# A change to a kernel

A Trainium2 kernel in raw Bass. Each change is traced through the code before it is run; then its result is given, and at the end why.

## The inputs

From the reference program:

~~~python
kernel_name = 'mk_cond_seq_d2_seqx_r4_2e5cb8'
~~~

The reference program's inputs, by name, type and shape:

~~~text
x: float32 [2, 1024, 256]
cond_2048: float32 [2, 512]
mask_BxS_ff1: float32 [2, 1024]
mask_BxSx1_fk1: float32 [2, 1024, 1]
L0_cond_norm_w: float32 [256]
L0_cond_norm_b: float32 [256]
L0_cond_q_w: float32 [256, 256]
L0_cond_q_b: float32 [256]
L0_cond_k_w: float32 [256, 256]
L0_cond_k_b: float32 [256]
L0_cond_v_w: float32 [256, 256]
L0_cond_v_b: float32 [256]
L0_cond_emb_w: float32 [512, 512]
L0_cond_emb_b: float32 [512]
L0_cond_sb_norm_w: float32 [256]
L0_cond_sb_norm_b: float32 [256]
L0_cond_out_w: float32 [256, 256]
L0_cond_out_b: float32 [256]
L1_cond_ln_w: float32 [256]
L1_cond_ln_b: float32 [256]
L1_cond_Wq: float32 [256, 256]
L1_cond_bq: float32 [256]
L1_cond_Wk: float32 [256, 256]
L1_cond_bk: float32 [256]
L1_cond_Wv: float32 [256, 256]
L1_cond_bv: float32 [256]
L1_cond_W_emb: float32 [512, 512]
L1_cond_b_emb: float32 [512]
L1_cond_ln2_w: float32 [256]
L1_cond_ln2_b: float32 [256]
L1_cond_W_out: float32 [256, 256]
L1_cond_b_out: float32 [256]
~~~

## The kernel

This version passes the check below. Parts that the changes do not touch are left out, as marked.

~~~python
from contextlib import ExitStack
from dataclasses import dataclass
import numpy as np
import concourse.bass as bass
from concourse import mybir
@dataclass(frozen=True)
class Unit:
    bank: object
    ready: object
    ready_at: int
    done: object
    done_at: int
# ... lines 13 to 19 left out
):
    F32, F32R = mybir.dt.float32, mybir.dt.float32r
    ALU, ACT, AX = mybir.AluOpType, mybir.ActivationFunctionType, mybir.AxisListType
    B, T, D = x.shape
    P = 128
    NT = T // P
    KC = D // P
    HALF = 512
    NH = T // HALF
    H0, H1 = 16, 8
    DH0, DH1 = D // H0, D // H1
    GH = 4
    GC = GH * DH0
    HG = H0 // GH
    G = B * HG
    E = cond.shape[1]
    EC = E // P
    EPS = 1e-5
    BIG = 1e6
    PARTS = 2
    PIECES = 3
    TILE = P // 2
    ROW_MASK = PIECES * DH0
    ROW_MAX = ROW_MASK + PARTS
    ROWS = ROW_MAX + PARTS
    SLOTS = 3
    VW = DH0 + 1
    SUBS = G * NH
    STEPS = SUBS * NT
    QT = HALF // P
# ... lines 50 to 54 left out
    COL = dict(zip(names, np.concatenate([[0], np.cumsum(sizes)[:-1]]).astype(int).tolist()))
    LAYERS = 4 * B * NH
    NV, NV0 = sum(sizes), COL["sb_w"]
    ctx = ExitStack()
    with ctx:
        def sb(name, shape, dt=F32):
            return ctx.enter_context(nc.sbuf_tensor(name, shape, dt))
        def sem(name):
            return ctx.enter_context(nc.semaphore(name))
# ... lines 64 to 66 left out
        qs = sb("qs", [P, SLOTS, GH // 2, HALF], F32R)
        ks = sb("ks", [P, HG, GH // 2, T], F32R)
        vp = sb("vp", [P, B, NT, H0, VW])
        prob = sb("prob", [P, 2, GH, HALF])
# ... lines 71 to 75 left out
        wo0 = sb("wo0", [P, KC, D])
# ... lines 77 to 80 left out
        ones = sb("ones", [P, P], F32R)
        blocks = sb("blocks", [P, P])
        vecs = sb("vecs", [NV0, P])
        vecs2 = sb("vecs2", [NV - NV0, P])
# ... lines 85 to 88 left out
        stats = sb("stats", [P, LAYERS, QT, 6])
# ... lines 90 to 108 left out
        qsum = sb("qsum", [P, B, NT, H1, 1])
        rqsum = sb("rqsum", [P, B, NT, H1, 1])
        att = sb("att", [P, B, KC, P])
# ... lines 112 to 115 left out
        TD = NT * D
# ... lines 117 to 122 left out
        mrow = late[:, TD:TD + T]
        braw = late[:, 4 * TD:4 * TD + 3 * D].rearrange("p (r d) -> p r d", d=D)
        bhi = late[:, 4 * TD + 2 * E:4 * TD + 2 * E + 3 * D].rearrange("p (r d) -> p r d", d=D)
        embw = late[:, 0:2 * TD].rearrange("p (l e c) -> p l e c", l=2, e=EC)
        parts = late[:, 2 * TD:4 * TD].rearrange("p (s r n) -> p s r n", s=2, r=PARTS)
        sT = [ctx.enter_context(nc.psum_tensor(f"sT{i}", [P, 2 * HALF], F32)) for i in range(2)]
        single = [ctx.enter_context(nc.psum_tensor(f"bank{i}", [P, HALF], F32)) for i in range(4, 8)]
        B8 = [sT[i // 2][:, (i % 2) * HALF:(i % 2 + 1) * HALF] for i in range(4)] + [t[:, :] for t in single]
# ... lines 131 to 141 stand in the diff
        kinds = [(kind, b, h) for kind in ("in0", "mid0", "in1", "mid1") for b in range(B) for h in range(NH)]
        z_ready = {key: sem("z_%s_%d_%d" % key) for key in kinds}
        silu_ready = {key: sem("silu_%s_%d_%d" % key) for key in kinds if key[0][:3] == "mid"}
        hi_ready, neg_ready, csplit, crow_ready = (sem(n) for n in ("hi_ready", "neg_ready", "csplit", "crow_ready"))
        sT_ready, exp_done, pv_done, yT_ready, rden_ready = (sem(n) for n in ("sT_ready", "exp_done", "pv_done", "yT_ready", "rden_ready"))
        scond_ready, emb_ready, mod_step, mod_ready = (sem(n) for n in ("scond_ready", "emb_ready", "mod_step", "mod_ready"))
        kmax_ready, kexp_ready, rk_ready, qmax_ready, qsub_ready, qexp_ready, qsum_ready, rq_ready = (sem(n) for n in ("kmax_ready", "kexp_ready", "rk_ready", "qmax_ready", "qsub_ready", "qexp_ready", "qsum_ready", "rq_ready"))
        pro_ready, pro_act, pro_dve = sem("pro_ready"), sem("pro_act"), sem("pro_dve")
# ... lines 150 to 168 stand in the diff
            spot = 2 * first
            for key in keys:
                while spot in held or (key[0] not in SMALL and spot % 2 == 0):
                    spot += 1
                at[key] = spot
                spot += 1
            return (spot + 1) // 2
        layer_at = {}
        def layer_norm(kind, b, h, first):
            layer_at[kind, b, h] = first
            return put([("T", kind, b, h, kc) for kc in range(KC)], first + 3)
        def layer_end(kind, b, h, first):
            return put([(kind, b, 2 * h + i) for i in range(2)], first)
        def projections(b, h, first):
            first = put([("keys", b, h, kc) for kc in range(KC)], first)
            first = put([("queries", b, 2 * h + i) for i in range(2)], first)
            return put([("values", b, 2 * h + i) for i in range(2)], first)
        last = put([("T", "in0", 1, h, kc) for h in range(NH) for kc in range(KC)], 1)
        last = put([("emb", 0), ("emb", 1)], last)
        last = put([("qk", 1, 0, n) for n in range(NH)], last)
        last = put([("embT", 0), ("embT", 1)], last)
        last = put([("qk", 1, hg, n) for hg in range(1, HG) for n in range(NH)], last)
        last = put([("v", 1, s) for s in range(4)], last)
        for h in range(NH):
            last = layer_norm("mid0", 0, h, NT * HG * (h + 1) + 1)
            last = layer_end("out0", 0, h, last + 1)
            last = layer_norm("in1", 0, h, last)
            last = projections(0, h, last)
            if h == 0:
                put([("qT", 0, h, kc) for kc in range(KC)], last + 1)
        last = put([("kT", 0, i) for i in range(4)], max(last, at["keys", 0, 1, 1] // 2 + 4))
        last = put([("qT", 0, 1, kc) for kc in range(KC)], last)
        last = put([("att", 0, kc) for kc in range(KC)], last)
        last = put([("y1", 0, s) for s in range(4)], last)
        layer_norm("mid1", 0, 0, last)
        last = layer_norm("mid1", 0, 1, last)
        first = layer_end("out1", 0, 0, last + 1)
        first = layer_norm("mid0", 1, 0, max(first - 3, NT * HG * 3 + 1))
        last = layer_end("out1", 0, 1, last + 3)
# ... lines 208 to 243 stand in the diff
        def layer_before(key):
            same = [other for other in LNS[:LN[key]] if other[2] == key[2]]
            return same[-1] if same else None
        pro_first = [("T", "in0", 0, h, kc) for h in range(NH) for kc in range(KC)]
        pro_first += [("qk", 0, hg, n) for hg in range(3) for n in range(NH)]
        pro_rest = [("qk", 0, 3, n) for n in range(NH)] + [("v", 0, s) for s in range(4)]
        pe_beside, dve_beside = [], []
        for i in range(AHEAD):
            pe_beside.append(stream[i])
            if i % 4 == 3 and i // 4 < len(pro_rest):
                pe_beside.append(pro_rest[i // 4])
            if i == MAXES + 3:
                pe_beside.append(("neg", 0))
            dve_beside.append(stream[i])
            if i % 4 == 1 and 1 <= i // 4 <= NH:
                dve_beside.append(pro_rest[i // 4 - 1])
            if i == MAXES + 3:
                dve_beside.append(("neg", 0))
# ... lines 262 to 274 left out
        def dve_layer(kind, h):
            return [("stats", kind, b, h, i) for i in range(QT)] + [("aggr", kind, b, h), ("z", kind, b, h)]
        dve_end = dve_layer("mid0", 1)
        for s in (2, 3):
            dve_end += [("out0", b, s)] + [("stats", "in1", b, 1, 2 * s - QT + i) for i in range(2)]
        dve_end += [("aggr", "in1", b, 1), ("z", "in1", b, 1)] + [("keys", b, 1, kc) for kc in range(KC)] + [("queries", b, s) for s in (2, 3)]
        dve_end += [("qsum", b, 1), ("recips", b)] + [("att", b, kc) for kc in range(KC)]
        dve_end += [("y1", b, 0), ("y1", b, 1)] + dve_layer("mid1", 0) + [("y1", b, 2), ("y1", b, 3)] + dve_layer("mid1", 1)
        dve_end += [("out1", b, s) for s in range(4)]
        unit = {}
        def place(order, banks, ready, on_act, on_dve, done_act, done_dve, taken=None):
            nth = {key: i + 1 for seq in (on_act, on_dve) for i, key in enumerate(seq)}
            held = [None] * len(banks)
            for i, key in enumerate(order):
                j = i % len(banks)
                if taken is not None:
                    j = min(range(len(banks)), key=lambda x: -len(order) if held[x] is None else taken[held[x]])
                former, held[j] = held[j], key
# ... lines 293 to 313 stand in the diff
        def cell(m):
            return m // 4 % 2, m % 2, m // 8, m // 2 % 2
        def where(k):
            s, c = divmod(k, NT)
            return s, c
        def group(s):
            b, hg = s // (HG * NH), s % HG
            return b, s // HG % NH, hg, b * HG + hg
# ... lines 322 to 324 left out
        def loads(eng, name, src, n, dst, base, done):
            at_row = COL[name] - base
            eng.dma_start(dst[at_row:at_row + n, :], src.rearrange("(r p) -> r p", p=P)).then_inc(done, 16)
        @block.sync
        def _(sp):
            pair = NT // 4
            for i in range(4):
                sp.dma_start(xs[:, i * pair:(i + 1) * pair, :], tiles(x)[:, i * pair:(i + 1) * pair, :]).then_inc(x_in[i], 16)
            for kc in range(KC):
                for side, src in enumerate((q_w, k_w)):
                    sp.dma_start(wqk[:, kc, :, side * GC:(side + 1) * GC],
                                 src[kc * P:(kc + 1) * P, :].rearrange("p (g c) -> p g c", c=GC)).then_inc(wqk_in, 16)
            half = NT // 2
            for i in range(2):
                sp.dma_start(xs[:, NT + i * half:NT + (i + 1) * half, :], tiles(x)[:, NT + i * half:NT + (i + 1) * half, :]).then_inc(x_in[4 + i], 16)
            sp.dma_start(wv0[:, :, :], v_w.rearrange("(k p) c -> p k c", p=P)).then_inc(wv_in, 16)
# ... lines 341 to 376 stand in the diff
                for two in range(2):
                    sp.dma_start(qs[two * TILE + ROW_MAX:two * TILE + ROWS, s % SLOTS, :, :].rearrange("r c n -> r (c n)").bitcast(F32),
                                 crows[two * per:(two + 1) * per, s % 2, :]).then_inc(cmax_in, 16)
            def load_mrow(b):
                if b > 0:
                    last = unit["att", b - 1, KC - 1]
                    sp.wait_ge(last.ready, last.ready_at)
                sp.dma_start(mrow, mask1[b].rearrange("t o -> (t o)").partition_broadcast(P)).then_inc(mrow_in, 16)
            def store(b, half):
                last = unit["out1", b, half * 2 + 1]
                sp.wait_ge(last.done, last.done_at)
# ... lines 388 to 394 stand in the diff
            load_keys(1)
            load_queries(1)
# ... lines 397 to 415 stand in the diff
                    load_max(s + 1)
                if c == 0 and SLOTS <= s + 2 < SUBS:
# ... lines 418 to 430 stand in the diff
            sp.wait_ge(stored, 2 * B * 16)
        @block.gpsimd
        def _(pool):
# ... lines 434 to 440 stand in the diff
            pool.memset(vp[:, :, :, :, DH0:VW].rearrange("p b t h o -> p (b t h) o"), 1.0).then_inc(vone_ready, 1)
            pool.memset(blocks[:, :], 0.0).then_inc(blocks_ready, 1)
            for j in range(P // DH1):
                pool.wait_ge(blocks_ready, 1 + j)
                pool.memset(blocks[j * DH1:(j + 1) * DH1, j * DH1:(j + 1) * DH1], 1.0).then_inc(blocks_ready, 1)
            pool.wait_ge(blocks_ready, 1 + P // DH1)
            def source(kind, b, t):
                if kind == "mid0":
# ... lines 449 to 466 left out
            def add_bias(kind, b, row):
                for h in range(NH):
                    pool.wait_ge(z_ready[kind, b, h], QT)
                pool.tensor_tensor(xs[:, b * NT:(b + 1) * NT, :], xs[:, b * NT:(b + 1) * NT, :],
                                   bias_rows[:, row:row + 1, :].to_broadcast([P, NT, D]), op=ALU.add).then_inc(biased, 1)
            def mask_row(b):
                pool.wait_ge(mrow_in, 16 * (b + 1))
                pool.tensor_scalar(mrow, mrow, 1.0, BIG, op0=ALU.subtract, op1=ALU.mult).then_inc(mrow_ready, 1)
# ... lines 475 to 491 left out
        def _(act):
# ... lines 493 to 501 left out
            def take(key, ending=False):
# ... lines 503 to 515 left out
                if kind == "qexp":
# ... lines 517 to 522 left out
                if kind == "T":
                    name, bb, h, kc = key[1:]
                    scale, bias = mod(name, bb, kc)
                    if name[:3] == "mid" and kc == 0:
                        act.wait_ge(mod_ready, 2)
                    func = ACT.Silu if ending and name[:3] == "mid" else ACT.Identity
                    act.activation(hT[:, kc, h * HALF:(h + 1) * HALF], u.bank, func, scale=scale, bias=bias).then_inc(u.done, 1)
                elif kind == "qk":
                    hg, n = key[2], key[3]
                    g = b * HG + hg
                    if g >= 2 and n == 0:
                        act.wait_ge(parts_out[g % 2], 16 * 5 * (g // 2))
                    act.activation(parts[:, g % 2, 0, n * HALF:(n + 1) * HALF].bitcast(F32R), u.bank, ACT.Identity, bias=col("qk_b", hg)).then_inc(hi_ready, 1)
                elif kind == "v":
                    for i in range(2):
                        t = 2 * key[2] + i
                        last = act.activation(vp[:, b, t, :, 0:DH0], u.bank[:, i * D:(i + 1) * D].rearrange("p (h c) -> p h c", c=DH0), ACT.Copy,
                                              scale=col("mask0", b * NT + t))
                    last.then_inc(u.done, 1)
                elif kind == "emb":
                    act.activation(erow[:, key[1], :], u.bank[0:B, :], ACT.Copy).then_inc(u.done, 1)
                elif kind == "values":
                    for i in range(2):
                        t = 2 * key[2] + i
                        last = act.activation(v1[:, t, :], u.bank[:, i * D:(i + 1) * D], ACT.Copy, scale=col("mask1", b * NT + t))
                    last.then_inc(u.done, 1)
                elif kind == "kT":
                    i = key[2]
                    act.activation(kN[:, 2 * i:2 * i + 2, :].rearrange("p t d -> p (t d)"), u.bank, ACT.Copy).then_inc(u.done, 1)
# ... lines 552 to 577 stand in the diff
            act.wait_ge(cols_ready, 2)
            act.activation(scond[:, :, :], cols[:, COL["cond"]:COL["cond"] + B * EC], ACT.Silu).then_inc(scond_ready, 1)
            for key in pro_rest:
                take(key)
            def exponential(k, u):
                s, c = where(k)
                act.wait_ge(sT_ready, 2 * k + u + 1)
                if u == 0 and k >= 2:
                    act.wait_ge(pv_done, k - 1)
                act.activation(prob[:, c % 2, 2 * u:2 * u + 2, :].rearrange("p j n -> p (j n)"), sT[u][:, :], ACT.Exp).then_inc(exp_done, 1)
            def copy_values(s):
                act.wait_ge(pv_done, NT * (s + 1))
                act.activation(yT[:, s % 2, :], acc, ACT.Copy).then_inc(yT_ready, 1)
# ... lines 591 to 606 stand in the diff
        @block.tensor
        def _(pe):
            def hT_there(kind, b, h):
                key = (kind, b, h)
                if kind[:3] == "mid" and ("T", *key, 0) in whole:
                    pe.wait_ge(silu_ready[key], 1)
                else:
                    last = unit[("T", *key, KC - 1)]
                    pe.wait_ge(last.done, last.done_at)
            def by_rows(o, w, s, row=None):
                last = None
                for i in range(2):
                    tokens = slice((2 * s + i) * P, (2 * s + i + 1) * P)
                    for kc in range(KC):
                        last = pe.matmul(o[:, i * D:(i + 1) * D], hT[:, kc, tokens], w[:, kc, :], start=(kc == 0), stop=(kc == KC - 1 and row is None))
                    if row is not None:
                        last = pe.matmul(o[:, i * D:(i + 1) * D], ones[:, :], brow[:, row, :], start=False, stop=True)
                return last
            def fill(key):
                kind, u = key[0], unit[key]
                o, last = u.bank, None
                if u.former is not None:
                    pe.wait_ge(u.former.done, u.former.done_at)
                if kind == "max":
                    s, m = key[1:]
                    b, n, hg, g = group(s)
# ... lines 633 to 641 stand in the diff
                elif kind == "neg":
                    s = key[1]
                    pe.wait_ge(neg_ready, s + 1)
                    last = pe.transpose(o[0:PARTS * GH * QT, 0:P], cpieces[:, s % 2].rearrange("p a r c -> p (a r c)"), ident[:, :])
                elif kind == "y":
# ... lines 647 to 650 left out
                elif kind == "T":
# ... lines 652 to 655 left out
                elif kind == "qk":
                    b, hg, n = key[1:]
                    hT_there("in0", b, n)
                    if b == 0 and hg == 0 and n == 0:
# ... lines 660 to 662 left out
                elif kind == "v":
                    b, s = key[1:]
                    if b == 0 and s == 0:
                        pe.wait_ge(wv_in, 16)
                        pe.wait_ge(brow_ready, 2)
                    last = by_rows(o, wv0, s, 0)
                elif kind == "emb":
                    l = key[1]
                    if l == 0:
                        pe.wait_ge(embw_in, 16 * 2)
# ... lines 673 to 681 left out
                elif kind in ("out0", "out1"):
                    b, s = key[1:]
                    hT_there("mid0" if kind == "out0" else "mid1", b, s // 2)
                    if kind == "out0" and b == 0 and s == 0:
                        pe.wait_ge(wo_in, 16)
# ... lines 687 to 722 left out
            def scores(k, u):
                s, c = where(k)
                b, n, hg, g = group(s)
                if u == 0 and c == 0:
                    pe.wait_ge(cmax_in, 32 * (s + 1))
                if k > 0:
                    pe.wait_ge(exp_done, 2 * (k - 1) + u + 1)
                for two in range(2):
                    rows = slice(two * TILE, two * TILE + ROWS)
                    last = pe.matmul(sT[u][:, two * HALF:(two + 1) * HALF], ks[rows, hg, u, c * P:(c + 1) * P],
                                     qs[rows, s % SLOTS, u, :], start=True, stop=True)
                last.then_inc(sT_ready, 1)
            def values(k):
                s, c = where(k)
                b, n, hg, g = group(s)
                pe.wait_ge(exp_done, 2 * k + 2)
                if c == 0:
                    if s > 0:
                        pe.wait_ge(yT_ready, s)
                    else:
                        pe.wait_ge(acc_ready, 1)
                        pe.wait_ge(vone_ready, 1)
                    done = unit["v", b, 3]
                    pe.wait_ge(done.done, done.done_at)
                for u in range(2):
                    for two in range(2):
                        j = 2 * two + u
                        last = pe.matmul(acc[32 * j:32 * j + VW, :], vp[:, b, c, hg * GH + j, :], prob[:, c % 2, 2 * u + two, :],
                                         start=(c == 0), stop=(c == NT - 1), skip_group_check=True)
                last.then_inc(pv_done, 1)
            pe.wait_ge(vec_in, 16 * 5)
            pe.wait_ge(ident_ready, 2)
            pe.transpose(B8[7][:, 0:NV0], vecs[:, :], ident[0:NV0, 0:NV0]).then_inc(vecT_ready, 1)
            for key in pro_first:
                fill(key)
            pe.wait_ge(vec2_in, 16 * 11)
            pe.wait_ge(cols_ready, 1)
            pe.transpose(B8[7][:, NV0:NV], vecs2[:, :], ident[0:NV - NV0, 0:NV - NV0]).then_inc(vecT_ready, 1)
            pe.wait_ge(cols_ready, 2)
            for key in pe_beside:
                fill(key)
# ... lines 764 to 780 stand in the diff
            pe.wait_ge(exp_done, 2 * STEPS)
            pe.wait_ge(ring_dve, len(dve_order))
            pe.wait_ge(ring_act, len(act_order))
            for key in end_order:
                fill(key)
        @block.vector
        def _(dve):
            counted = []
            def source(kind, b, t):
                if kind == "mid0":
                    return y_all[:, b, t, :]
                return q1[:, t, :] if kind == "mid1" else xs[:, b * NT + t, :]
            def layer_stats(kind, b, h, i):
# ... lines 794 to 796 left out
                else:
                    former = {"mid0": ("y", (b * NH + h) * HG + HG - 1), "in1": ("out0", b, t // 2), "mid1": ("y1", b, t // 2)}[kind]
                    dve.wait_ge(unit[former].done, unit[former].done_at)
                dve.bn_stats(stats[:, L, i, :], source(kind, b, t)).then_inc(stat_ready, 1)
                counted.append((kind, b, h, i))
            def aggregate(kind, b, h):
                L = LN[kind, b, h]
                dve.wait_ge(stat_ready, len(counted))
                for i in range(QT):
                    dve.bn_aggr(mv[:, L, i, :], stats[:, L, i, :]).then_inc(aggr_ready, 1)
# ... lines 807 to 834 left out
            def take(key):
# ... lines 836 to 842 left out
                if kind == "qsum":
                    half = key[2]
                    t0, t1 = half * NT // 2, (half + 1) * NT // 2
                    dve.wait_ge(qexp_ready, 4 * b + 2 * half + 2)
# ... lines 847 to 849 left out
                if kind == "recips":
                    dve.wait_ge(qsum_ready, 2 * b + 2)
                    dve.reciprocal(rqsum[:, b], qsum[:, b]).then_inc(rq_ready, 1)
# ... lines 853 to 858 left out
                if kind == "max":
                    s, m = key[1:]
                    c, two, t, half = cell(m)
                    r = (two * 2 + c) * QT + t
                    dve.tensor_reduce(halfmax[:, s % 2, r, half:half + 1], o, axis=AX.X, op=ALU.max, negate=True).then_inc(u.done, 1)
                    if m == MAXES - 1:
# ... lines 865 to 867 left out
                        both = negmax[:, s % 2, :].rearrange("p (two c) -> p two c", two=2)
                        dve.tensor_copy(cpieces[:, s % 2, :, 0, :].bitcast(F32R), both).then_inc(csplit, 1)
                        dve.wait_ge(csplit, 2 * s + 2)
                        dve.tensor_tensor(cpieces[:, s % 2, :, 1, :].bitcast(F32R), both, cpieces[:, s % 2, :, 0, :], op=ALU.subtract).then_inc(neg_ready, 1)
                elif kind == "neg":
                    s = key[1]
                    if s >= 2:
                        dve.wait_ge(cmax_in, 32 * (s - 1))
                    dve.tensor_copy(crows[:, s % 2, :], o[0:PARTS * GH * QT, 0:P]).then_inc(u.done, 1)
                    dve.wait_ge(u.done, u.done_at)
                    dve.engine_nop().then_inc(crow_ready, 1)
                elif kind == "y":
                    s = key[1]
                    bb, n, hg, g = group(s)
                    src = o.rearrange("p (u c) -> p u c", c=32)
                    dve.reciprocal(rden[:, s % 2, :, :], src[:, :, DH0:DH0 + 1]).then_inc(rden_ready, 1)
                    dve.wait_ge(rden_ready, s + 1)
                    dst = y_all[:, bb, QT * n:QT * (n + 1), hg * GC:(hg + 1) * GC].rearrange("p t (j c) -> p t j c", c=DH0)
                    dve.tensor_tensor(dst, o.rearrange("p (t j c) -> p t j c", t=QT, c=32)[:, :, :, 0:DH0],
                                      rden[:, s % 2, :, :].rearrange("p (t j) o -> p t j o", t=QT).to_broadcast([P, QT, GH, DH0]), op=ALU.mult).then_inc(u.done, 1)
                elif kind == "qk":
                    hg, n = key[2:]
# ... lines 890 to 894 left out
                elif kind == "embT":
                    l = key[1]
                    dve.tensor_tensor(emb[:, l], o[:, 0:2 * KC * B].rearrange("p (o b) -> p o b", b=B), by_col(f"emb_b{l}", 2 * KC), op=ALU.add).then_inc(u.done, 1)
# ... lines 898 to 901 left out
                elif kind in ("out0", "out1"):
                    s = key[2]
                    if s == 0:
                        dve.wait_ge(biased, 1 + b + 2 * int(kind == "out1"))
                    xt = xs[:, b * NT + 2 * s:b * NT + 2 * s + 2, :]
                    dve.tensor_tensor(xt, xt, o.rearrange("p (t d) -> p t d", d=D), op=ALU.add).then_inc(u.done, 1)
                elif kind == "keys":
                    n, kc = key[2:]
                    if kc == 0 and n == 0:
                        dve.wait_ge(mrow_ready, b + 1)
                    c = COL["bk"] + kc
                    dve.scalar_tensor_tensor(out=kE[:, kc, n * HALF:(n + 1) * HALF], in0=o, scalar=cols[:, c:c + 1],
                                             in1=mrow[:, n * HALF:(n + 1) * HALF], op0=ALU.add, op1=ALU.add).then_inc(u.done, 1)
# ... lines 915 to 917 left out
                elif kind == "queries":
# ... lines 919 to 922 left out
                    dve.tensor_tensor(q1[:, 2 * s:2 * s + 2, :].rearrange("p t (h c) -> p (t h) c", c=DH1), heads(o), mx.to_broadcast([P, 2 * H1, DH1]), op=ALU.subtract).then_inc(u.done, 1)
                    dve.wait_ge(u.done, u.done_at)
                    dve.engine_nop().then_inc(qsub_ready, 1)
                elif kind == "att":
                    kc = key[2]
                    if kc == 0:
                        dve.wait_ge(rk_ready, b + 1)
                        dve.wait_ge(blocks_ready, 1 + P // DH1)
                    dve.scalar_tensor_tensor(out=att[:, b, kc, :], in0=o[:, 0:P], scalar=rksum[:, b, kc:kc + 1], in1=blocks[:, :],
                                             op0=ALU.mult, op1=ALU.mult).then_inc(u.done, 1)
                elif kind == "y1":
# ... lines 934 to 936 left out
                    dve.tensor_tensor(q1[:, 2 * s:2 * s + 2, :].rearrange("p t (h c) -> p (t h) c", c=DH1), heads(o),
                                      rqsum[:, b, 2 * s:2 * s + 2].rearrange("p t h o -> p (t h) o").to_broadcast([P, 2 * H1, DH1]), op=ALU.mult).then_inc(u.done, 1)
# ... lines 939 to 951 left out
            dve.tensor_copy(cols[:, 0:NV0], B8[7][:, 0:NV0]).then_inc(cols_ready, 1)
            normalise("in0", 0, 1)
            dve.wait_ge(braw_in, 16 * 6)
            dve.wait_ge(zero_ready, 1)
            dve.tensor_copy(brow[0:1, :, :], braw[0:1, :, :]).then_inc(brow_ready, 1)
            dve.tensor_copy(bhi[32:33, :, :].bitcast(F32R), braw[32:33, :, :]).then_inc(bhi_ready, 1)
            dve.wait_ge(bhi_ready, 1)
            dve.tensor_tensor(brow[32:33, :, :], braw[32:33, :, :], bhi[32:33, :, :], op=ALU.subtract).then_inc(brow_ready, 1)
            for key in pro_first:
                if key[0] == "qk":
                    take(key)
            dve.wait_ge(vecT_ready, 2)
            dve.tensor_copy(cols[:, NV0:NV], B8[7][:, NV0:NV]).then_inc(cols_ready, 1)
            for h in range(NH):
                for i in range(QT):
                    layer_stats("in0", 1, h, i)
# ... lines 968 to 981 stand in the diff
                take(key)
_INS = ["x", "cond_2048", "mask_BxS_ff1", "mask_BxSx1_fk1",
        "L0_cond_norm_w", "L0_cond_norm_b", "L0_cond_q_w", "L0_cond_q_b", "L0_cond_k_w", "L0_cond_k_b", "L0_cond_v_w", "L0_cond_v_b",
        "L0_cond_emb_w", "L0_cond_emb_b", "L0_cond_sb_norm_w", "L0_cond_sb_norm_b", "L0_cond_out_w", "L0_cond_out_b",
        "L1_cond_ln_w", "L1_cond_ln_b", "L1_cond_Wq", "L1_cond_bq", "L1_cond_Wk", "L1_cond_bk", "L1_cond_Wv", "L1_cond_bv",
        "L1_cond_W_emb", "L1_cond_b_emb", "L1_cond_ln2_w", "L1_cond_ln2_b", "L1_cond_W_out", "L1_cond_b_out"]
def kernel(**inputs):
# ... lines 989 to 992 left out
    for name in _INS:
        a = np.ascontiguousarray(inputs[name])
        arrays[f"in_{name}"] = a
        args.append(nc.dram_tensor(f"in_{name}", a.shape, mybir.dt.from_np(a.dtype), kind="ExternalInput").ap())
    shape = arrays["in_x"].shape
    args.append(nc.dram_tensor("out_x", shape, mybir.dt.float32, kind="ExternalOutput").ap())
# ... lines 999 to 1001 left out
~~~

## The check

Each version is built for the chip and then run in the instruction-level simulator with its race detector on. The run must end, and the outputs must be finite and agree with the reference within bounds. A version can fail by a data race, a semaphore race, a deadlock, NaN or inf, wrong values, a read of memory that it has not written, or a refusal by the build. The simulator fills memory that was never written with NaN and refuses most reads of bytes that still belong to an earlier tile. The race detector takes semaphore waits and drains, with what follows from them, as order. Queue order serves between TensorE's matmuls and transposes, except in the row-tile case below; on another engine it does not order a compute instruction's write after an earlier compute instruction's read, whatever the distance. It also counts as data races, when nothing orders them, two engines on one PSUM bank and 32-partition quadrant, reads included; two matmuls from different row tiles of one tiling mode into one bank and quadrant; and two Pool instructions in which different Q7 cores both read or both write the same 16 partitions, the cores being counted from each operand's start partition. A wait on an engine's compute instruction covers its earlier compute instructions. Most reads of SBUF or PSUM bytes last written under another tensor's name are refused, padding included.

## Change 1, to the kernel above

~~~diff
--- before.py
+++ after.py
@@ -131,11 +131,11 @@
         acc = B8[4]
         x_in = [sem(f"x_in{i}") for i in range(6)]
         vec_in, vec2_in, wqk_in, wv_in, row_in, wo_in, m16_in, embw_in, w1_in = (sem(n) for n in ("vec_in", "vec2_in", "wqk_in", "wv_in", "row_in", "wo_in", "m16_in", "embw_in", "w1_in"))
-        mrow_in, mask_out, fill_in, rows_in, braw_in, cmax_in, stored = (sem(n) for n in ("mrow_in", "mask_out", "fill_in", "rows_in", "braw_in", "cmax_in", "stored"))
+        mrow_in, mask_out, rows_in, braw_in, cmax_in, stored = (sem(n) for n in ("mrow_in", "mask_out", "rows_in", "braw_in", "cmax_in", "stored"))
         q_in = [sem(f"q_in{i}") for i in range(SLOTS)]
         k_in = [sem(f"k_in{i}") for i in range(HG)]
         parts_out = [sem(f"parts_out{i}") for i in range(2)]
-        ident_ready, half_ready, ones_ready, zero_ready, bhi_ready, brow_ready, blocks_ready, vone_ready, biased, mrow_ready = (sem(n) for n in ("ident_ready", "half_ready", "ones_ready", "zero_ready", "bhi_ready", "brow_ready", "blocks_ready", "vone_ready", "biased", "mrow_ready"))
+        ident_ready, half_ready, ones_ready, one_ready, zero_ready, bhi_ready, brow_ready, blocks_ready, vone_ready, biased, mrow_ready = (sem(n) for n in ("ident_ready", "half_ready", "ones_ready", "one_ready", "zero_ready", "bhi_ready", "brow_ready", "blocks_ready", "vone_ready", "biased", "mrow_ready"))
         vecT_ready, cols_ready, msplit, mparts_ready, acc_ready = (sem(n) for n in ("vecT_ready", "cols_ready", "msplit", "mparts_ready", "acc_ready"))
         stat_ready, aggr_ready, var_ready, sqrt_ready, pow_ready, shift_ready = (sem(n) for n in ("stat_ready", "aggr_ready", "var_ready", "sqrt_ready", "pow_ready", "shift_ready"))
         pow_first = sem("pow_first")
@@ -150,19 +150,16 @@
         ring_ready, ring_act, ring_dve = sem("ring_ready"), sem("ring_act"), sem("ring_dve")
         end_ready, end_act, end_dve = sem("end_ready"), sem("end_act"), sem("end_dve")
         mask_rows = nc.dram_tensor("mask_rows", [B, PARTS, T], F32, kind="Internal").ap()
-        stack_rows = nc.dram_tensor("stack_rows", [G, 2 * GH, ROW_MAX, T], F32, kind="Internal").ap()
+        stack_rows = nc.dram_tensor("stack_rows", [G, P, PIECES, T], F32, kind="Internal").ap()
         ON_ACT = {"T", "v", "values", "kT", "qT", "emb"}
         stream = [("max", s, m) for s in range(SUBS) for m in range(MAXES)]
         def maxima(k, p):
             at = AHEAD + 4 * k + 2 * p
             return stream[at:at + 2]
-        def later(at, by=1):
-            i = 2 * at[0] + at[1] + by
-            return i // 2, i % 2
         SMALL = {"T", "kT", "qT", "att", "embT"}
         at = {}
         for s in range(SUBS - 1):
-            at["y", s] = 2 * NT * (s + 1) + 1
+            at["y", s] = 2 * NT * (s + 1) + 2
             at["neg", s + 1] = 2 * NT * (s + 1) - 3
         def put(keys, first):
             held = set(at.values())
@@ -208,36 +205,38 @@
         first = layer_end("out0", 1, 0, first + 1)
         first = layer_norm("in1", 1, 0, first)
         projections(1, 0, max(first, last))
-        spots = [(k, p) for k in range(STEPS + 2) for p in range(2)]
-        pe_at, act_at, dve_at = ({spot: [] for spot in spots} for _ in range(3))
-        begins = {key: (i // 2, i % 2) for key, i in at.items()}
-        for key, spot in begins.items():
-            assert spot[0] < STEPS
-            pe_at[spot].append(key)
+        pe_at, act_at, dve_mid, dve_at = ({k: [] for k in range(STEPS + 2)} for _ in range(4))
+        begins = {key: i // 2 for key, i in sorted(at.items(), key=lambda item: item[1])}
+        for key, k in begins.items():
+            assert k < STEPS
+            pe_at[k].append(key)
             if key[0] == "qk":
-                act_at[spot].append(key)
-                dve_at[later(spot)].append(key)
+                act_at[k].append(key)
+                dve_mid[k + 1].append(key)
             elif key[0] in ON_ACT:
-                act_at[spot].append(key)
+                act_at[k].append(key)
             else:
-                dve_at[spot].append(key)
+                dve_at[k].append(key)
             if key[0] == "keys" and key[2] == NH - 1 and key[1] == 0:
-                act_at[later(spot, 2)].append(("kexp", key[1], key[3]))
+                act_at[k + 1].append(("kexp", key[1], key[3]))
             if key[0] == "queries":
-                act_at[later(spot)].append(("qexp", key[1], key[2]))
+                act_at[k + 1].append(("qexp", key[1], key[2]))
             if key[0] == "queries" and key[2] % 2:
-                dve_at[later(spot, 3)].append(("qsum", key[1], key[2] // 2))
-        dve_at[later(begins["values", 0, 3], 4)].append(("recips", 0))
+                dve_at[k + 2].append(("qsum", key[1], key[2] // 2))
+        dve_at[begins["values", 0, 3] + 2].append(("recips", 0))
         for (kind, b, h), k in layer_at.items():
             for i in range(QT):
-                dve_at[k, i // 2].append(("stats", kind, b, h, i))
-            dve_at[k + 1, 0].append(("aggr", kind, b, h))
+                (dve_mid if i < 2 else dve_at)[k].append(("stats", kind, b, h, i))
+            dve_mid[k + 1].append(("aggr", kind, b, h))
             if kind == "mid0" or (kind == "mid1" and h == 1):
-                spot = begins["T", kind, b, h, 1]
                 for hh in ([h] if kind == "mid0" else range(NH)):
-                    act_at[spot].append(("silu", kind, b, hh))
+                    act_at[begins["T", kind, b, h, 1]].append(("silu", kind, b, hh))
+        def dve_step(k):
+            if k >= STEPS:
+                return dve_mid[k] + dve_at[k]
+            return maxima(k, 0) + dve_mid[k] + maxima(k, 1) + dve_at[k]
         LNS = [("in0", b, h) for b in range(B) for h in range(NH)]
-        LNS += [key[1:] for spot in spots for key in dve_at[spot] if key[0] == "aggr"]
+        LNS += [key[1:] for k in range(STEPS + 2) for key in dve_step(k) if key[0] == "aggr"]
         on_pool = LNS[NH:]
         LNS += [("mid0", B - 1, 1), ("in1", B - 1, 1), ("mid1", B - 1, 0), ("mid1", B - 1, 1)]
         LN = {key: i for i, key in enumerate(LNS)}
@@ -293,21 +292,21 @@
                 unit[key] = Unit(banks[j], ready, i + 1, done_act if key[0] in ON_ACT else done_dve, nth[key], unit.get(former))
         pro_order = pro_first + pro_rest
         in_ring = [key for key in pe_beside if key[0] in ("max", "neg")]
-        for spot in spots:
-            in_ring += (maxima(*spot) if spot[0] < STEPS else []) + pe_at[spot]
+        for k in range(STEPS):
+            in_ring += maxima(k, 0) + maxima(k, 1) + pe_at[k]
         in_ring.append(("y", SUBS - 1))
         whole = set(in_ring)
         dve_order = [key for key in dve_beside if key in whole]
         act_order, taken = [], {key: i - len(dve_order) for i, key in enumerate(dve_order)}
-        for i, spot in enumerate(spots):
-            now = (maxima(*spot) if spot[0] < STEPS else []) + [key for key in dve_at[spot] if key in whole]
-            also = [key for key in act_at[spot] if key in whole and key[0] in ON_ACT]
+        for k in range(STEPS + 2):
+            now = [key for key in dve_step(k) if key in whole]
+            also = [key for key in act_at[k] if key in whole and key[0] in ON_ACT]
             for j, key in enumerate(now + also):
-                taken[key] = 16 * i + j
+                taken[key] = 16 * k + j
             dve_order += now
             act_order += also
         dve_order.append(("y", SUBS - 1))
-        taken["y", SUBS - 1] = 16 * len(spots)
+        taken["y", SUBS - 1] = 16 * (STEPS + 2)
         place(pro_order, B8[0:4], pro_ready, [key for key in pro_order if key[0] in ON_ACT], [key for key in pro_order if key[0] == "qk"], pro_act, pro_dve)
         place(in_ring, B8[5:8], ring_ready, act_order, dve_order, ring_act, ring_dve, taken)
         place(end_order, B8[0:8], end_ready, [key for key in act_end if key in end_order], [key for key in dve_end if key in end_order], end_act, end_dve)
@@ -341,36 +340,49 @@
             sp.wait_ge(mparts_ready, 1)
             for b in range(B):
                 sp.dma_start(mask_rows[b].rearrange("r (t p) -> t r p", p=P), mparts[b * NT:(b + 1) * NT, :, :]).then_inc(mask_out, 16)
-            sp.wait_ge(ones_ready, 1)
-            one = ones[0:PARTS, :].bitcast(F32).unsqueeze(1)
+            sp.wait_ge(one_ready, 1)
+            one = prob[0:PARTS, 0, 0:2, :].rearrange("r j n -> r (j n)").unsqueeze(1)
             for two in range(2):
                 rows = slice(two * TILE + ROW_MASK, two * TILE + ROW_MAX)
-                sp.dma_start(qs[rows, :, :, :].rearrange("r s c (a x) -> r (s c a) x", x=P).bitcast(F32), one.to_broadcast([PARTS, SLOTS * 2 * QT, P])).then_inc(rows_in, 16)
+                sp.dma_start(qs[rows, :, :, :].rearrange("r s c x -> r s (c x)").bitcast(F32), one.to_broadcast([PARTS, SLOTS, T])).then_inc(rows_in, 16)
                 rows = slice(two * TILE + ROW_MAX, two * TILE + ROWS)
-                sp.dma_start(ks[rows, :, :, :].rearrange("r s c (a x) -> r (s c a) x", x=P).bitcast(F32), one.to_broadcast([PARTS, HG * 2 * NT, P])).then_inc(rows_in, 16)
+                sp.dma_start(ks[rows, :, :, :].rearrange("r g c x -> r (g c) x").bitcast(F32), one.to_broadcast([PARTS, HG * 2, T])).then_inc(rows_in, 16)
             sp.wait_ge(mask_out, 16 * B)
-            for b in range(B):
-                sp.dma_start(stack_rows[b * HG:(b + 1) * HG, GH:2 * GH, ROW_MASK:ROW_MAX, :].rearrange("g x r n -> g x (r n)"),
-                             mask_rows[b].rearrange("r n -> (r n)").unsqueeze(0).unsqueeze(0).to_broadcast([HG, GH, PARTS * T])).then_inc(fill_in, 16)
+            for two in range(2):
+                rows = slice(two * TILE + ROW_MASK, two * TILE + ROW_MAX)
+                sp.dma_start(ks[rows, :, :, :].rearrange("r g c x -> r (g c) x").bitcast(F32), mask_rows[0].unsqueeze(1).to_broadcast([PARTS, HG * 2, T])).then_inc(rows_in, 16)
+            for at_row in (0, 32):
+                for i, src in enumerate((v_b, bq, bv)):
+                    sp.dma_start(braw[at_row:at_row + 1, i, :], src.rearrange("(o d) -> o d", o=1)).then_inc(braw_in, 16)
+            for name, src, n in (("sb_w", sb_norm_w, KC), ("sb_b", sb_norm_b, KC),
+                                 ("emb_b0", emb_b, 2 * KC), ("ln_w", ln_w, KC), ("ln_b", ln_b, KC), ("bk", bk, KC),
+                                 ("ln2_w", ln2_w, KC), ("ln2_b", ln2_b, KC), ("emb_b1", b_emb, 2 * KC),
+                                 ("cond", cond.rearrange("b e -> (b e)"), B * EC), ("mask1", mask1.rearrange("b t o -> (b t o)"), B * NT)):
+                loads(sp, name, src, n, vecs2, NV0, vec2_in)
             def store_parts(g):
                 last = unit["qk", g // HG, g % HG, NH - 1]
                 sp.wait_ge(last.done, last.done_at)
-                for xs_of, r, piece in ((slice(0, 2 * GH), 0, 0), (slice(0, GH), 1, 0), (slice(GH, 2 * GH), 2, 0), (slice(0, GH), 2, 1), (slice(GH, 2 * GH), 1, 1)):
-                    sp.dma_start(stack_rows[g, xs_of, r * DH0:(r + 1) * DH0, :], parts[xs_of.start * DH0:xs_of.stop * DH0, g % 2, piece, :]).then_inc(parts_out[g % 2], 16)
+                for side, both, single in ((1, 0, 2), (0, 1, 0)):
+                    rows = slice(side * GC, (side + 1) * GC)
+                    sp.dma_start(stack_rows[g, rows, both:both + 2, :], parts[rows, g % 2, :, :]).then_inc(parts_out[g % 2], 16)
+                    sp.dma_start(stack_rows[g, rows, single, :], parts[rows, g % 2, 0, :]).then_inc(parts_out[g % 2], 16)
             def load_keys(g):
                 if g >= HG:
                     sp.wait_ge(sT_ready, 2 * NT * (g + 1))
-                sp.wait_ge(parts_out[g % 2], 16 * 5 * (g // 2 + 1))
+                sp.wait_ge(parts_out[g % 2], 16 * 4 * (g // 2 + 1))
                 for two in range(2):
-                    sp.dma_start(ks[two * TILE:two * TILE + ROW_MAX, g % HG, :, :].bitcast(F32),
-                                 stack_rows[g, GH + 2 * two:GH + 2 * two + 2, :, :].rearrange("c r n -> r c n")).then_inc(k_in[g % HG], 16)
+                    src = stack_rows[g, GC + two * GC // 2:GC + (two + 1) * GC // 2, :, :].rearrange("(c p) r n -> (p r) c n", c=2)
+                    sp.dma_start(ks[two * TILE:two * TILE + ROW_MASK, g % HG, :, :].bitcast(F32), src).then_inc(k_in[g % HG], 16)
+                    if g >= HG:
+                        sp.dma_start(ks[two * TILE + ROW_MASK:two * TILE + ROW_MAX, g % HG, :, :].bitcast(F32),
+                                     mask_rows[g // HG].unsqueeze(1).to_broadcast([PARTS, 2, T])).then_inc(k_in[g % HG], 16)
             def load_queries(s):
                 b, n, hg, g = group(s)
                 if s >= SLOTS:
                     sp.wait_ge(sT_ready, 2 * NT * (s - SLOTS + 1))
                 for two in range(2):
-                    sp.dma_start(qs[two * TILE:two * TILE + ROW_MASK, s % SLOTS, :, :].bitcast(F32),
-                                 stack_rows[g, 2 * two:2 * two + 2, 0:ROW_MASK, n * HALF:(n + 1) * HALF].rearrange("c r n -> r c n")).then_inc(q_in[s % SLOTS], 16)
+                    src = stack_rows[g, two * GC // 2:(two + 1) * GC // 2, :, n * HALF:(n + 1) * HALF].rearrange("(c p) r n -> (p r) c n", c=2)
+                    sp.dma_start(qs[two * TILE:two * TILE + ROW_MASK, s % SLOTS, :, :].bitcast(F32), src).then_inc(q_in[s % SLOTS], 16)
             def load_max(s):
                 sp.wait_ge(crow_ready, s + 1)
                 per = PARTS * GH * QT // 2
@@ -388,7 +400,6 @@
                 at_tile = b * NT + half * NT // 2
                 sp.dma_start(tiles(out)[:, at_tile:at_tile + NT // 2, :], xs[:, at_tile:at_tile + NT // 2, :]).then_inc(stored, 16)
             store_parts(0)
-            sp.wait_ge(fill_in, 16 * B)
             load_keys(0)
             load_queries(0)
             store_parts(1)
@@ -397,19 +408,19 @@
             store_parts(2)
             load_keys(2)
             load_queries(2)
-            sp.dma_start(wo0[:, :, :], out_w.rearrange("(k p) c -> p k c", p=P)).then_inc(wo_in, 16)
+            store_parts(3)
+            load_keys(3)
+            for i, src in enumerate((emb_w, W_emb)):
+                sp.dma_start(embw[:, i], src.rearrange("(e p) c -> p e c", p=P)).then_inc(embw_in, 16)
+            load_max(0)
             for i, src in enumerate((out_b, b_out)):
                 sp.dma_start(bias_rows[:, i, :], src.partition_broadcast(P)).then_inc(row_in, 16)
-            for i, src in enumerate((emb_w, W_emb)):
-                sp.dma_start(embw[:, i], src.rearrange("(e p) c -> p e c", p=P)).then_inc(embw_in, 16)
-            store_parts(3)
-            load_keys(3)
+            sp.dma_start(wo0[:, :, :], out_w.rearrange("(k p) c -> p k c", p=P)).then_inc(wo_in, 16)
             for i, src in enumerate((Wq, Wk, Wv, W_out)):
                 sp.dma_start(w1[:, i], src.rearrange("(k p) c -> p k c", p=P)).then_inc(w1_in, 16)
-            load_max(0)
             for k in range(STEPS):
                 for g in range(HG, G):
-                    if k == begins["qk", 1, g % HG, 1][0] + 2:
+                    if k == begins["qk", 1, g % HG, 1] + 2:
                         store_parts(g)
                 s, c = where(k)
                 if c == NT - 2 and s + 1 < SUBS:
@@ -418,13 +429,13 @@
                     load_queries(s + 2)
                 if c == 0 and HG <= s - 1 < G:
                     load_keys(s - 1)
-                if k == begins["embT", 1][0] + 2:
+                if k == begins["embT", 1] + 2:
                     sp.wait_ge(emb_ready, 2)
                     load_mrow(0)
-                if k == begins["att", 0, 1][0] + 2:
+                if k == begins["att", 0, 1] + 2:
                     load_mrow(1)
                 for half in range(2):
-                    if k == begins["out1", 0, 2 * half + 1][0] + 2:
+                    if k == begins["out1", 0, 2 * half + 1] + 2:
                         store(0, half)
             for half in range(2):
                 store(B - 1, half)
@@ -434,7 +445,9 @@
             pool.memset(ident[:, :], 0.0).then_inc(ident_ready, 1)
             pool.memset(neghalf[:, :], -0.5)
             pool.memset(ones[:, :].bitcast(F32), 1.0).then_inc(ones_ready, 1)
+            pool.memset(prob[0:PARTS, 0, 0:2, :], 1.0).then_inc(one_ready, 1)
             pool.wait_ge(ident_ready, 1)
+            pool.wait_ge(one_ready, 1)
             pool.affine_select(out=ident[:, :], in_=ident[:, :], compare_op=ALU.not_equal, fill=1.0, base=0,
                                pattern=[[-1, P]], channel_multiplier=1).then_inc(ident_ready, 1)
             pool.memset(brow[:, :, :].bitcast(F32), 0.0).then_inc(zero_ready, 1)
@@ -552,26 +565,18 @@
                 elif kind == "qT":
                     n, kc = key[2:]
                     act.activation(qT[:, kc, n * HALF:(n + 1) * HALF], u.bank, ACT.Copy).then_inc(u.done, 1)
-            def rows(name, src, n, first=False):
-                loads(act, name, src, n, vecs if first else vecs2, 0 if first else NV0, vec_in if first else vec2_in)
+            def rows(name, src, n):
+                loads(act, name, src, n, vecs, 0, vec_in)
             act.dma_start(m16[:, :], mask0.rearrange("b (t p) -> (b t) p", p=P)).then_inc(m16_in, 16)
-            rows("norm_w", norm_w, KC, True)
-            rows("norm_b", norm_b, KC, True)
+            rows("norm_w", norm_w, KC)
+            rows("norm_b", norm_b, KC)
             for side, src in enumerate((q_b, k_b)):
                 act.dma_start(vecs[COL["qk_b"]:COL["qk_b"] + HG, side * GC:(side + 1) * GC],
                               src.rearrange("(g c) -> g c", c=GC)).then_inc(vec_in, 16)
-            rows("mask0", mask0.rearrange("b t -> (b t)"), B * NT, True)
+            rows("mask0", mask0.rearrange("b t -> (b t)"), B * NT)
             for h in range(NH):
                 act.wait_ge(var_ready, h + 1)
                 act.activation(rstd[:, h, :], var[:, h, :], ACT.Sqrt).then_inc(sqrt_ready, 1)
-            for at_row in (0, 32):
-                for i, src in enumerate((v_b, bq, bv)):
-                    act.dma_start(braw[at_row:at_row + 1, i, :], src.rearrange("(o d) -> o d", o=1)).then_inc(braw_in, 16)
-            for name, src, n in (("sb_w", sb_norm_w, KC), ("sb_b", sb_norm_b, KC),
-                                 ("emb_b0", emb_b, 2 * KC), ("ln_w", ln_w, KC), ("ln_b", ln_b, KC), ("bk", bk, KC),
-                                 ("ln2_w", ln2_w, KC), ("ln2_b", ln2_b, KC), ("emb_b1", b_emb, 2 * KC),
-                                 ("cond", cond.rearrange("b e -> (b e)"), B * EC), ("mask1", mask1.rearrange("b t o -> (b t o)"), B * NT)):
-                rows(name, src, n)
             act.wait_ge(cols_ready, 1)
             for key in pro_first:
                 take(key)
@@ -591,16 +596,13 @@
             for k in range(STEPS):
                 s, c = where(k)
                 exponential(k, 0)
-                for key in act_at[k, 0]:
-                    take(key)
+                exponential(k, 1)
                 if c == 0 and s > 0:
                     copy_values(s - 1)
-                exponential(k, 1)
-                for key in act_at[k, 1]:
+                for key in act_at[k]:
                     take(key)
-            for spot in spots[2 * STEPS:]:
-                for key in act_at[spot]:
-                    take(key)
+            for key in act_at[STEPS] + act_at[STEPS + 1]:
+                take(key)
             copy_values(SUBS - 1)
             for key in act_end:
                 take(key, True)
@@ -633,9 +635,9 @@
                     c, two, t, half = cell(m)
                     if m == 0:
                         if s == 0:
-                            pe.wait_ge(rows_in, 16 * 4)
+                            pe.wait_ge(rows_in, 16 * 6)
                         if n == 0:
-                            pe.wait_ge(k_in[hg], 32 * (b + 1))
+                            pe.wait_ge(k_in[hg], 32 + 64 * b)
                         pe.wait_ge(q_in[s % SLOTS], 32 * (s // SLOTS + 1))
                     rows = slice(two * TILE, two * TILE + ROW_MAX)
                     last = pe.matmul(o, qs[rows, s % SLOTS, c, t * P:(t + 1) * P], ks[rows, hg, c, half * HALF:(half + 1) * HALF], start=True, stop=True)
@@ -764,17 +766,15 @@
             for key in pro_order[-4:]:
                 pe.wait_ge(unit[key].done, unit[key].done_at)
             for k in range(STEPS):
+                for key in maxima(k, 0):
+                    fill(key)
                 scores(k, 0)
-                for key in maxima(k, 0):
+                scores(k, 1)
+                for key in maxima(k, 1):
                     fill(key)
                 if k > 0:
                     values(k - 1)
-                for key in pe_at[k, 0]:
-                    fill(key)
-                scores(k, 1)
-                for key in maxima(k, 1):
-                    fill(key)
-                for key in pe_at[k, 1]:
+                for key in pe_at[k]:
                     fill(key)
             values(STEPS - 1)
             fill(("y", SUBS - 1))
@@ -968,14 +968,8 @@
                 aggregate("in0", 1, h)
             for key in dve_beside:
                 take(key)
-            for k in range(STEPS):
-                for p in range(2):
-                    for key in maxima(k, p):
-                        take(key)
-                    for key in dve_at[k, p]:
-                        take(key)
-            for spot in spots[2 * STEPS:]:
-                for key in dve_at[spot]:
+            for k in range(STEPS + 2):
+                for key in dve_step(k):
                     take(key)
             take(("y", SUBS - 1))
             for key in dve_end:
~~~

### Trace

1. The hunks in order.
 - Semaphores: `fill_in` goes, `one_ready` comes.
 - `stack_rows` becomes `[G, P, PIECES, T]`; `later` goes; `("y", s)` moves from slot 2·NT·(s+1)+1 to +2.
 - Scheduling goes from (k, p) spots to steps k, with `dve_mid`, `dve_at` and `dve_step`; `LNS` follows.
 - `in_ring`, `dve_order`, `act_order` and `taken` are rebuilt per k.
 - SP: row fills read `prob`; mask rows go straight to `ks`; the `braw` and `vecs2` loads move to SP; `store_parts`, `load_keys` and `load_queries` are rewritten.
 - SP: the `fill_in` wait goes, late weight loads are reordered, and `begins[...]` loses its `[0]`.
 - Pool: a memset of `prob[0:PARTS, 0, 0:2, :]` and a wait on it.
 - ACT: loads removed; both exponentials precede `copy_values` and `act_at[k]`.
 - PE: `rows_in` target 96, `k_in` target `32 + 64 * b`; new order within a step. DVE: one loop over `dve_step(k)`.

2. Sizes. `.rearrange("r j n -> r (j n)")` of 2×512 gives 1024, and broadcasting to `[PARTS, SLOTS, T]` needs T = 1024. Then NT = 8 and NH = 2. `wqk` takes 2·GC columns and `side * GC` rows of a 128-row tensor: GC = 64, DH0 = 16, D = 256, HG = 4, KC = 2, and B = 2, so G = 8. ROW_MASK = 48, ROW_MAX = 50, ROWS = 52.

3. Row fills. Who writes `prob` before SP reads it? Pool memsets it and increments `one_ready`; SP has `sp.wait_ge(one_ready, 1)`. The destinations are `[2, 3, 1024]` for `qs` and `[2, 8, 1024]` for `ks`, matching the broadcasts. Can ACT overwrite `prob` in `exponential(0, 0)` during those reads? ACT waits `sT_ready` ≥ 1, and PE raises that after the first maximum, which has `pe.wait_ge(rows_in, 16 * 6)`. The DMAs on `rows_in` number 4 + 2 = 6, so 96 is the full total. By the Trainium skill's DMA page, the full increment means the data has landed. This closes.

4. Mask rows. `mask_rows[0].unsqueeze(1)` is `[2, 1, 1024]`, broadcast to `[2, 8, 1024]`, after `sp.wait_ge(mask_out, 16 * B)`. For batch 1, `load_keys(g)` with g ≥ 4 adds two mask DMAs to two key DMAs, so `k_in[hg]` goes 32, then 96. PE's `32 + 64 * b` gives 32 and 96. This closes.

5. Piece layout. The old code gave queries r0 = hi, r1 = hi, r2 = lo, and keys r0 = hi, r1 = lo, r2 = hi. New, side 1 (keys): `both` = 0 puts hi, lo in r0, r1, and `single` = 2 puts hi in r2. Side 0 (queries): `both` = 1 puts hi, lo in r1, r2, and `single` = 0 puts hi in r0. The three products match. On load, `(c p) r n -> (p r) c n` merges p (stride 3T) with r (stride T), giving 48 rows ordered 3p + r on both operands; a contraction does not care about that shared order. Values close.

6. The count of `parts_out`. `store_parts(g)` now issues 2 sides × 2 DMAs = 4, each `.then_inc(parts_out[g % 2], 16)`, so 64 per group; it used to issue 5, or 80. `load_keys` was changed to `16 * 4 * (g // 2 + 1)`: 64 for g = 0 and 1, 128 for g = 2 and 3. SP's side is consistent.

7. Does any other wait use `parts_out`? In ACT's `take`, for `kind == "qk"`, stands `if g >= 2 and n == 0: act.wait_ge(parts_out[g % 2], 16 * 5 * (g // 2))`. It guards the reuse of `parts[:, g % 2]`. The ACT hunk starts at the `qT` branch and the previous one ends in Pool's memsets, so this line is untouched. For g = 2 it asks for `parts_out[0]` ≥ 80.

8. Values by hand. `store_parts(0)` raises `parts_out[0]` by 64. `store_parts(1)` raises `parts_out[1]`, another semaphore. The next increments of `parts_out[0]` come from `store_parts(2)`. Could that be issued before ACT passes? It starts with `last = unit["qk", 0, 2, 1]` and `sp.wait_ge(last.done, last.done_at)`. "qk" is not in `ON_ACT`, so this is DVE's `pro_dve` count for the sixth qk: groups 0, 1, 2 with n = 0, 1 in `pro_first`.

9. Can DVE reach that sixth count while ACT stands at qk (0, 2, 0)? DVE's qk lines are left out. ACT writes the high piece and raises `hi_ready`, a semaphore made for DVE's subtraction of that piece. After groups 0 and 1, `hi_ready` is at 4, and the fifth increment lies behind ACT's blocked wait. The wait on `hi_ready` itself is among the missing lines, but the low piece is the bank minus the high piece, so DVE needs it. The cycle is ACT waits SP's `store_parts(2)`, SP waits DVE's sixth qk, and DVE waits ACT's fifth `hi_ready`.

10. Is ACT certain to come here? `for key in pro_first: take(key)` runs the T units and then qk for hg 0, 1, 2. Group 2 with n = 0 is reached in the prologue, whatever the schedule. The 64 is a final value for this stage, so no timing meets 80.

11. Could something stop the run before this? The moved loads: `braw_in` still gets 2 × 3 = 6 DMAs for `dve.wait_ge(braw_in, 16 * 6)`, and `vec2_in` gets 11 for `vec2_in` ≥ 176. They now stand behind `mparts_ready`, `one_ready` and `mask_out`. `one_ready` needs only Pool's start. The producer of `mparts_ready` is left out, so that ordering rests on unseen lines; if it failed, the result would also be a hang.

12. The Pool order. `ident` is memset, then `affine_select` waits `ident_ready` ≥ 1 and `one_ready` ≥ 1. The added memset touches only partitions 0 and 1 of `prob`, which nothing else uses then. This closes.

13. Step order on PE and ACT. At k = 8s, ACT runs both exponentials, then `copy_values(s - 1)` waits `pv_done` ≥ 8s; PE's `values(8s - 1)` runs in the same step after both `scores`, which need `exp_done` of the step before and, at c = 0, `cmax_in` ≥ 32·(s + 1). `values(8s)` in the next step waits `yT_ready` ≥ s. `("y", s)` at step 8(s+1)+1 follows that copy. No cycle is visible here, and this part lies after the prologue anyway.

14. Weighing. The layout, the masks and the fill counts agree with their waits. The one mismatch is ACT's guard, still scaled by 5 DMAs per group while SP now sends 4. It comes first, in the prologue, on every schedule. The forecast is a hang: ACT waits for `parts_out[0]` ≥ 80 with 64 available, and the rest comes only after ACT goes on.

Verdict before the run: it deadlocks (chance of passing: 3 in 100).

### Result

The version deadlocked.

~~~text
DeadlockException: Deadlock detected!
simulate(): machine quiescent with 12 timeline(s) still parked — deadlock:
  Core 0: DVE waits for ACT, ACT waits for SP, SP waits for DVE.
  Core 0: DVE is stuck at I-4840 (TensorScalarPtr, kernel.py:893): hi_ready (Sem177) is 4 and must be >= 5. ACT I-461 (Activation, kernel.py:548) would add 1, but ACT is stuck at it; 11 more instructions would add to it.
  Core 0: ACT is stuck at I-461 (Activation, kernel.py:548): parts_out0 (Sem128) is 64 and must be >= 80. SP I-112 (DMACopy, kernel.py:367) would add 16, but SP is stuck at it; 11 more instructions would add to it.
  Core 0: SP is stuck at I-112 (DMACopy, kernel.py:367): pro_dve (Sem200) is 4 and must be >= 6. DVE I-4840 (TensorScalarPtr, kernel.py:893) would add 1, but DVE is stuck at it; 3 more instructions would add to it.
  Core 0: PE is stuck at I-1398 (EventSemap
~~~

## Trying a fix

Steps 7 to 9 found it: ACT I-461 wants `parts_out0` at 80, has 64; DVE wants `hi_ready` 5, has 4; SP wants `pro_dve` 6, has 4. The PE entry is cut. The guard needs factor 4. A self-wait, `mid0` statistics before `("y", 3)` in step 33, is mended too.

~~~diff
--- before.py
+++ after.py
@@ -188,5 +188,5 @@
         last = put([("v", 1, s) for s in range(4)], last)
         for h in range(NH):
-            last = layer_norm("mid0", 0, h, NT * HG * (h + 1) + 1)
+            last = layer_norm("mid0", 0, h, NT * HG * (h + 1) + 2)
             last = layer_end("out0", 0, h, last + 1)
             last = layer_norm("in1", 0, h, last)
@@ -201,5 +201,5 @@
         last = layer_norm("mid1", 0, 1, last)
         first = layer_end("out1", 0, 0, last + 1)
-        first = layer_norm("mid0", 1, 0, max(first - 3, NT * HG * 3 + 1))
+        first = layer_norm("mid0", 1, 0, max(first - 3, NT * HG * 3 + 2))
         last = layer_end("out1", 0, 1, last + 3)
         first = layer_end("out0", 1, 0, first + 1)
@@ -545,5 +545,5 @@
                     g = b * HG + hg
                     if g >= 2 and n == 0:
-                        act.wait_ge(parts_out[g % 2], 16 * 5 * (g // 2))
+                        act.wait_ge(parts_out[g % 2], 16 * 4 * (g // 2))
                     act.activation(parts[:, g % 2, 0, n * HALF:(n + 1) * HALF].bitcast(F32R), u.bank, ACT.Identity, bias=col("qk_b", hg)).then_inc(hi_ready, 1)
                 elif kind == "v":
~~~

ACT now asks 64, 128 and 192, which earlier stores supply. Slot 66 puts `("y", 3)` in `dve_at[33]`, after the `dve_mid[33]` statistics that wait for it; starting `mid0` at 34 and 66 places them after `y`. By hand, the last placed unit falls in step 117, below 128. The risk is left-out Pool and DVE lines that depend on the new step order; a pass is likely. Chance of passing: 77 in 100.

The patched version passed the check.

The run confirms that the patched version ends with agreeing outputs; it was not run on a chip. The guard again matches four DMAs, which cures the first fault without extra order, and the change stays whole; batch 0's `mid0` layers start one step later. No run tested the hunks singly. By hand count the raised floor, 98, stays under `first - 3` = 99, so that hunk moved nothing. Step 117 is the last step that `put` fills; `("y", 14)`, set directly in `at`, stands in step 121, which is also below 128.

## Why change 1 failed

A wait on a counting semaphore must not ask for more than can be added before it opens, and to cover a set of DMAs by their own increments it must ask for all that they add: here 16 for each of four per earlier group on that semaphore. Before the change five DMAs matched the factor 5. With factor 4 the guard opens when all DMAs of the earlier groups on that semaphore have landed. The same waits would hang a chip.

The second fault follows another rule: an in-order engine cannot get past a wait for a count that needs one of its own later instructions. In `layer_stats` the `else` branch waits on `unit[former].done`, and for `mid0` the former is a `y` that DVE itself finishes. Before the change `("y", 3)` stood at slot 65, one half-step before the statistics at slot 66. The change moved it into their step, where `dve_mid` precedes `dve_at`; step 65 repeats this with `("y", 7)`. This was read from the code, where the lines of `take` that lead to `layer_stats` are left out; no run stopped at it.

The trace in hindsight. Steps 7 to 10 decided it, and the message confirms them.

Step 13, "No cycle is visible here", is false by the printed lines: at step 33 DVE takes the first two `mid0` statistics, which wait for `("y", 3)`, before it takes `("y", 3)` itself. The step traced PE and ACT but not the order inside `dve_step`. Step 14, "The one mismatch is ACT's guard", is false for the same reason.

Step 9 inferred DVE's `hi_ready` wait from left-out lines, and the result settles it. Step 11's doubt about `mparts_ready` is settled as harmless: SP got past it to `store_parts(2)`.

To carry over. When a change alters how many DMAs feed a semaphore, recompute every wait on it on every engine. When it regroups a schedule, check on each in-order engine that an instruction's producer on that same engine still comes earlier in that engine's order.
